# A change to a kernel

A Trainium2 kernel in raw Bass. Each change is traced through the code before it is run; then its result is given, and at the end why.

## The inputs

From the reference program:

~~~python
kernel_name = 'mk_adaln_d1_jaxref_r8_2f5bc7'
~~~

The reference program's inputs, by name, type and shape:

~~~text
L0_attn_x: float32 [16, 256, 128]
L0_attn_W_DQ: float32 [128, 32]
L0_attn_W_UQ: float32 [32, 128]
L0_attn_W_QR: float32 [32, 64]
L0_attn_W_DKV: float32 [128, 32]
L0_attn_W_UK: float32 [32, 128]
L0_attn_W_UV: float32 [32, 128]
L0_attn_W_KR: float32 [128, 4]
L0_attn_W_O: float32 [128, 128]
L0_ffn_norm_weight: float32 [128]
L0_ffn_router_weight: float32 [8, 128]
L0_ffn_gate_up_weight: float32 [8, 704, 128]
L0_ffn_down_weight: float32 [8, 128, 352]
L0_ffn_residual_alpha: float32 []
L0_c: float32 [16, 128]
L0_wmod: float32 [128, 768]
~~~

## The kernel

This version passes the check below. Parts that the changes do not touch are left out, as marked.

~~~python
import math
import numpy as np
import concourse.bass as bass
from concourse import mybir
from contextlib import ExitStack
B, S, D = 16, 256, 128
P = 128
T = S // P
H, DH, DR, DL = 16, 8, 4, 32
DQK = DH + DR
E, HID = 8, 352
HW = 3 * P
NT = B * T
NTOK = B * S
SG = 8
STATS_AFTER = {-1: 1, 0: 2, 1: 3}
LN_EPS, RMS_EPS = 1e-5, 1e-6
SC = 1.0 / math.sqrt(DQK)
E_HI = float(np.exp(np.float32(80.0) * np.float32(SC)))
E_LO = float(np.exp(np.float32(-80.0) * np.float32(SC)))
HG = 8
QR = HG * DQK
NG = H // HG
COMBOS = [(0, 0), (0, 1), (1, 0), (0, 2), (2, 0), (1, 1)]
NC = len(COMBOS)
STAGES = (-3, -2, -1, 0, 1, 2, 3)
KST = 96
NPAIR = H // 2
VW = 32
QBLK = NTOK // P + 1
QROWS = QBLK * P
DUMMY = E * QBLK
NBLK = (2 * NTOK) // P + E - 1
PAYW = D + 2
PADID = 1 << 20
C_ID, C_UT, C_ONE, C_MASK, C_TRIG, C_SIGN = 0, 128, 256, 384, 512, 1024
C_IOTA = C_SIGN + NG * QR
C_BASE0 = C_IOTA + E
C_ID0 = C_BASE0 + E
C_BLK = C_ID0 + 4
C_PAD = C_BLK + NBLK
CW = C_PAD + PAYW
W_A, W_B, W_QA, W_QB, W_K, W_V, W_O, W_R = 0, 128, 256, 448, 640, 832, 960, 1088
W_NW, W_AL, W_CT, WW = 1096, 1097, 1098, 1114
def adaln_kernel(nc, x, consts, wsmall, wmod, gup, down, out):
    fp32, bf16 = mybir.dt.float32, mybir.dt.bfloat16
    i32, u32 = mybir.dt.int32, mybir.dt.uint32
    ALU, ACT, AX = mybir.AluOpType, mybir.ActivationFunctionType, mybir.AxisListType
    queue = nc.dram_tensor("queue", [(DUMMY + 1) * P, PAYW], fp32).ap()
    ydram = nc.dram_tensor("ydram", [2 * NTOK, D], fp32).ap()
    qdram = nc.dram_tensor("qdram", [2, 3, QR, NG * S], bf16).ap()
    kdram = nc.dram_tensor("kdram", [2, 3, QR, NG * S], bf16).ap()
    modrow = nc.dram_tensor("modrow", [B, 5 * D], fp32).ap()
    ctx = ExitStack()
    with ctx:
        def sb(name, shape, dt=fp32):
            return ctx.enter_context(nc.sbuf_tensor(name, shape, dt))
        def sem(name):
            return ctx.enter_context(nc.semaphore(name))
        cst = sb("cst", [P, CW])
        ws = sb("ws", [P, WW])
        wm = sb("wm", [P, 6 * D])
        xall = sb("xall", [P, NT * D])
# ... lines 64 to 91 left out
        stq = sb("stq", [P, 2, H, S], bf16)
        stk = sb("stk", [P, 2, H, S], bf16)
        va = sb("va", [P, 2, T, H * VW])
        pt = sb("pt", [P, NPAIR, 2, 2 * S])
        ot = sb("ot", [P, 4, S])
        rden = sb("rden", [P, T, H])
        at = sb("at", [P, T, H * DH])
# ... lines 99 to 112 left out
        pl = sb("pl", [P, 2, T, 2, PAYW])
# ... lines 114 to 128 left out
        SCB = [ctx.enter_context(nc.psum_tensor(f"SC{n}", [P, 2, 512], fp32)) for n in range(2)]
        OB, FA, FB, BK = (ctx.enter_context(nc.psum_tensor(n, [P, 512], fp32)) for n in ("OB", "FA", "FB", "BK"))
# ... lines 131 to 144 left out
        bc_in, scat = [s["bc_in0"], s["bc_in1"]], [s["scat0"], s["scat1"]]
        DMA = 16
        def need(eng, sm, value):
            if isinstance(value, int) and value <= 0:
                return
            eng.wait_ge(sm, value)
        def apart(eng):
            eng.wait_ge(s["cst_in"], DMA)
        def schedule(eng, emit):
            def stages(i):
                return [0 <= i - behind < B for behind in STAGES]
            for i in range(-3, 4):
                emit((0, i), *stages(i))
            with eng.Fori(2, 6) as j:
                emit((j, 0), *stages(4))
                emit((j, 1), *stages(5))
            for i in range(12, B + 3):
                emit((0, i), *stages(i))
        def batches(i):
            return [(i[0], i[1] - behind) for behind in STAGES]
        def num(b):
            return 2 * b[0] + b[1]
        def peeled(i):
            return num(i) if isinstance(i[0], int) else None
        def par(b):
            return b[1] % 2
        def half(b):
            return b[0] + b[1] // 2
        def xtile(b, t=0, n=T):
            if isinstance(b[0], int):
                return slice((num(b) * T + t) * D, (num(b) * T + t + n) * D)
            return bass.ds(b[0] * (2 * T * D) + (b[1] * T + t) * D, n * D)
        def col(b, n=1):
            if isinstance(b[0], int):
                return slice(num(b) * n, num(b) * n + n)
            return bass.ds(b[0] * (2 * n) + b[1] * n, n)
        NE1 = E - 1
        XBUF = 8
        UNR2 = XBUF
        M0, M1 = 2, (NBLK - 2) // UNR2
        cnt = sb("cnt", [P, E])
        cnti = sb("cnti", [P, E], i32)
        nbf = sb("nbf", [P, E])
        bend = sb("bend", [P, E])
        padi = sb("padi", [1, E], i32)
        wrow = sb("wrow", [P, E])
        ge = sb("ge", [1, NBLK, E])
        gw = sb("gw", [1, NBLK, NE1])
        bf_ = sb("bf_", [1, 3, NBLK])
        bi = sb("bi", [1, 2, NBLK], i32)
        xb = sb("xb", [P, XBUF, PAYW])
        xTs = sb("xTs", [P, 2, P])
        sg = sb("sg", [P, 2, HW])
        hidT = sb("hidT", [P, 2, HW])
        wgu = sb("wgu", [P, 2, 2, HW])
        ysb = sb("ysb", [P, XBUF, D])
        gba = pt[:, 0:2, :, :].rearrange("p s h c -> p (s h c)").rearrange("p (b d) -> p b d", d=D)
        NCH = 8
        TCH = NT // NCH
        ybuf = [st[:, :, :, :].rearrange("p a h n -> p (a h n)").bitcast(fp32) for st in (stq, stk)]
        GUB, XP, YP = SCB, (OB, FA), (FB, BK)
        names2 = """table_step table_ready pad_ready padded z_wgu wgu_ready gba_in xt_done xts_ready gu_done
            sg_ready hid_ready y_done y_ready yin0 yin1 yin2 yin3 yin4 yin5 yin6 yin7
            sum1 sum2 sum3 out_done""".split()
        s.update({n: sem(n) for n in names2})
        xb_in = [sem(f"xb_in{n}") for n in range(XBUF)]
        yscat = [sem(f"yscat{n}") for n in range(XBUF)]
        def nb_(k):
            return UNR2 * k[0] + k[1]
        def slot(k):
            return k[1] % XBUF
        def uses(k):
            return k[0] + k[1] // XBUF
        def block_steps(eng, step):
            step((0, -2), True, False, False)
            step((0, -1), True, True, False)
            step((0, 0), True, True, False)
            for n in range(1, M0 * UNR2):
                step((0, n), True, True, True)
            with eng.Fori(M0, M1) as m:
                for n in range(UNR2):
                    step((m, n), True, True, True)
            for n in range(M1 * UNR2, NBLK - 2):
                step((0, n), True, True, True)
            step((0, NBLK - 2), False, True, True)
            step((0, NBLK - 1), False, False, True)
            step((0, NBLK), False, False, True)
        REGS, LOADED = 8, 4
        def expert_registers(eng):
            experts = [eng.alloc_register(f"expert{n}") for n in range(REGS)]
            def load(k):
                n = LOADED if not isinstance(k[0], int) else min(LOADED, NBLK - nb_(k))
                if n <= 0:
                    return
                at = slice(nb_(k), nb_(k) + n) if isinstance(k[0], int) else bass.ds(k[0] * UNR2 + k[1], n)
                eng.reg_load([experts[(k[1] + c) % REGS] for c in range(n)], bi[0:1, 0, at])
            def expert(b):
                return nc.snap(experts[b[1] % REGS]).with_bounds(min_val=0, max_val=E - 1)
            return load, expert
        def plus(k, n):
            return (k[0], k[1] + n)
        block = ctx.enter_context(nc.Block())
        @block.sync
        def _(sp):
# ... lines 249 to 252 left out
            sp.dma_start(wm[:, :], wmod).then_inc(s["wm_in"], DMA)
            sp.dma_start(cst[:, :], consts).then_inc(s["cst_in"], DMA)
            for n in range(1, 4):
                sp.dma_start(xs[:, 8 * n:8 * n + 8, :], xv[:, 8 * n:8 * n + 8, :]).then_inc(s["x_in"], DMA)
            sp.wait_ge(s["mrow_ready"], 1)
            sp.dma_start(modrow, mrow[:, :]).then_inc(s["modrow_out"], DMA)
            sp.wait_ge(s["cst_in"], DMA)
            sp.dma_start(queue[DUMMY * P:(DUMMY + 1) * P, :], cst[:, C_PAD:C_PAD + PAYW]).then_inc(s["dummy_out"], DMA)
            sp.wait_ge(s["modrow_out"], DMA)
            sp.wait_ge(s["z_stack"], 4)
            def load_bc(a):
                need(sp, s["base_ready"], num(a) - 1)
                src = modrow[col(a), 0:4 * D].to_broadcast([P, 4 * D])
                sp.dma_start(bc[:, par(a), :], src).then_inc(bc_in[par(a)], DMA)
            def part_out(parts, dram, ready, written, f):
                apart(sp)
                for r in ready:
                    need(sp, s[r], num(f) + 1)
                need(sp, s["pv_done"], 4 * num(f) - 7)
                sp.dma_start(dram[par(f)].rearrange("s q n -> q s n"), parts[:, :, :]).then_inc(s[written], DMA)
            def stack(dram, dst, arrived, written, side, f):
                need(sp, s[written], DMA * num(f) + DMA)
                need(sp, s["sc_done"], NPAIR * num(f) - NPAIR)
                for n, combo in enumerate(COMBOS):
                    sp.dma_start(dst[n * DQK:(n + 1) * DQK, par(f), :, :],
                                 dram[par(f), combo[side]].rearrange("(r h) (g n) -> r (h g) n", h=HG, g=NG))\
                      .then_inc(arrived[par(f)], DMA)
            def emit(i, pre, front, vproj, attn, back, norm, route):
                g, f, v, a, r, u, q = batches(i)
                if front:
                    part_out(ks, kdram, ("k1_ready", "k2_ready", "k3_ready"), "k_out", f)
                    part_out(qs, qdram, ("q1_ready", "q2_ready", "q3_ready"), "q_out", f)
                if attn:
                    load_bc(a)
                if front:
                    stack(kdram, stk, stk_in, "k_out", 1, f)
                    stack(qdram, stq, stq_in, "q_out", 0, f)
                if peeled(i) == B - 1:
                    sp.dma_start(gu[:, :], gup).then_inc(s["w_in"], DMA)
                    sp.dma_start(dn[:, :], down).then_inc(s["w_in"], DMA)
            schedule(sp, emit)
            sp.wait_ge(s["pad_ready"], 1)
            _, rows = nc.values_load_multi_w_load_instructions(
                padi[0:1, :], engines=[mybir.EngineType.SP], min_val=0, max_val=DUMMY * P - P)
            for row in rows:
                sp.dma_start(queue[bass.ds(row, P), :], cst[:, C_PAD:C_PAD + PAYW]).then_inc(s["padded"], DMA)
            def load(k, count, ready=lambda: None):
                first = nb_(k)
                at = slice(first, first + count) if isinstance(k[0], int) else bass.ds(k[0] * UNR2, count)
                apart(sp)
                _, rows = nc.values_load_multi_w_load_instructions(
                    bi[0:1, 1, at], engines=[mybir.EngineType.SP], min_val=0, max_val=DUMMY * P)
                ready()
                for n, row in enumerate(rows):
                    b = plus(k, n)
                    need(sp, yscat[slot(b)], uses(b) * DMA)
                    sp.dma_start(xb[:, slot(b), :], queue[bass.ds(row, P), :]).then_inc(xb_in[slot(b)], DMA)
            def queues_written():
                sp.wait_ge(scat[0], B // 2 * 4 * DMA)
                sp.wait_ge(scat[1], B // 2 * 4 * DMA)
                sp.wait_ge(s["dummy_out"], DMA)
                sp.wait_ge(s["padded"], E * DMA)
            sp.wait_ge(s["table_ready"], 1)
            load((0, 0), UNR2, queues_written)
            sp.wait_ge(s["pv_done"], 4 * B)
            gb_rows = modrow[:, 4 * D:5 * D].rearrange("(o b) d -> o b d", o=1)
            sp.dma_start(gba[:, :, :], gb_rows.to_broadcast([P, B, D])).then_inc(s["gba_in"], DMA)
            with sp.Fori(1, M1) as m:
                load((m, 0), UNR2)
            load((M1, 0), NBLK - M1 * UNR2)
            for n in range(XBUF):
                sp.wait_ge(yscat[n], (NBLK - n + XBUF - 1) // XBUF * DMA)
            yv = ydram.rearrange("(k n p) d -> p k n d", p=P, k=2)
            ov = out.rearrange("b (t p) d -> p (b t) d", p=P)
            for n in range(NCH):
                for k in range(2):
                    sp.dma_start(ybuf[k][:, n * TCH * D:(n + 1) * TCH * D].rearrange("p (t d) -> p t d", d=D),
                                 yv[:, k, n * TCH:(n + 1) * TCH, :]).then_inc(s[f"yin{n}"], DMA)
            for n in range(NCH):
                sp.wait_ge(s["sum3"], n + 1)
                sp.dma_start(ov[:, n * TCH:(n + 1) * TCH, :],
                             xall[:, n * TCH * D:(n + 1) * TCH * D].rearrange("p (t d) -> p t d", d=D))\
                  .then_inc(s["out_done"], DMA)
            sp.wait_ge(s["out_done"], NCH * DMA)
        @block.tensor
        def _(pe):
            mm = nc.tensor.matmul
            pe.wait_ge(s["sil_ready"], 1)
            pe.wait_ge(s["wm_in"], DMA)
            mm(OB[:, 0:B], wm[:, 0:D], scT[:, :], start=True, stop=True)
# ... lines 343 to 345 left out
            def scores(a, p):
                if p == 0:
                    need(pe, stq_in[par(a)], (half(a) + 1) * (DMA * NC))
                    need(pe, stk_in[par(a)], (half(a) + 1) * (DMA * NC))
                need(pe, s["exp_done"], NPAIR * num(a) + (p - 1))
                for hh in range(2):
                    h = 2 * p + hh
                    dst = SCB[p % 2][:, hh, :]
                    mm(dst[:, 0:S], stk[0:KST, par(a), h, 0:P], stq[0:KST, par(a), h, 0:S], start=True, stop=True)
                    last = mm(dst[:, S:S + P], stk[0:KST, par(a), h, P:S], stq[0:KST, par(a), h, P:S],
                              start=True, stop=True)
                last.then_inc(s["sc_done"], 1)
            def modulation_left():
                pe.wait_ge(s["modt_ready"], 1)
                pe.wait_ge(s["mrow_ready"], 1)
                pe.wait_ge(s["bf_ready"], 2)
            def values(a, g):
# ... lines 363 to 369 left out
                for kt in range(T):
                    for n in range(4):
                        h = 4 * g + n
                        src = pt[:, h // 2, h % 2, 0:S] if kt == 0 else pt[:, h // 2, h % 2, S:S + P]
                        last = mm(OB[VW * n:VW * n + VW, (g % 2) * S + kt * P:(g % 2) * S + S],
                                  va[:, par(a), kt, h * VW:(h + 1) * VW], src, start=(kt == 0), stop=(kt == 1))
                last.then_inc(s["pv_done"], 1)
            def emit(i, pre, front, vproj, attn, back, norm, route):
                g, f, v, a, r, u, q = batches(i)
# ... lines 379 to 433 left out
                if route:
# ... lines 435 to 438 left out
                    R = FB[:, 0:3 * E]
# ... lines 440 to 495 left out
            def step(k, x, g, d):
                if g:
                    b = plus(k, 1)
                    need(pe, s["wgu_ready"], nb_(b) + 1)
                    need(pe, s["xts_ready"], nb_(b) + 1)
                    need(pe, s["hid_ready"], nb_(b) - 1)
                    for n in range(2):
                        for c in range(3):
                            last = mm(GUB[b[1] % 2][:, n, c * P:(c + 1) * P], wgu[:, b[1] % 2, n, c * P:(c + 1) * P],
                                      xTs[:, b[1] % 2, :], start=True, stop=True)
                    last.then_inc(s["gu_done"], 1)
                if x:
                    b = plus(k, 2)
                    need(pe, xb_in[slot(b)], (uses(b) + 1) * DMA)
                    need(pe, s["xts_ready"], nb_(b) - 1)
                    nc.tensor.transpose(XP[b[1] % 2][:, 0:P], xb[:, slot(b), 0:D], ident).then_inc(s["xt_done"], 1)
                if d:
                    b = plus(k, -1)
                    need(pe, s["hid_ready"], nb_(b) + 1)
                    need(pe, s["y_ready"], nb_(b) - 1)
                    e = expert(b)
                    for n in range(3):
                        last = mm(YP[b[1] % 2][:, 0:D], hidT[:, b[1] % 2, n * P:(n + 1) * P],
                                  dn[:, bass.ds(e * (3 * D) + n * D, D)], start=(n == 0), stop=(n == 2))
                    last.then_inc(s["y_done"], 1)
                if k[1] % LOADED == LOADED - 1 and k[1] > 0:
                    load_experts(plus(k, 2))
# ... lines 523 to 528 left out
            def exps(a, p):
                need(act, s["sc_done"], NPAIR * num(a) + (p + 1))
                need(act, s["pv_done"], 4 * num(a) + (p // 2 - 3))
                af(pt[:, p, :, 0:S + P], SCB[p % 2][:, :, 0:S + P], ACT.Exp, scale=SC)\
                    .then_inc(s["exp_done"], 1)
            def copy_out(a, hf):
                need(act, s["pv_done"], 4 * num(a) + (2 * hf + 2))
                need(act, s["ot_done"], num(a))
                af(ot[:, 2 * hf:2 * hf + 2, :].rearrange("p g n -> p (g n)"), OB[:, :], ACT.Copy)\
                    .then_inc(s["o_ready"], 1)
            def normalise(g):
                groups = {0: 1, SG // T: 2, SG // T + 2: NT // SG}
                if peeled(g) in groups:
                    act.wait_ge(s["shift1_ready"], groups[peeled(g)])
                need(act, s["xT_done"], num(g))
                for t in range(T):
                    cols = slice(num(g) * T + t, num(g) * T + t + 1) if isinstance(g[0], int) else \
                        bass.ds(g[0] * (2 * T) + g[1] * T + t, 1)
                    last = af(xn[:, t * D:(t + 1) * D], xall[:, xtile(g, t, 1)], ACT.Identity,
                              scale=rstd1[:, cols], bias=shift1[:, cols])
                last.then_inc(s["xn_ready"], 1)
# ... lines 550 to 633 left out
            def step(k, x, g, d):
                if x:
                    b = plus(k, 2)
                    need(act, s["gu_done"], nb_(b) - 1)
                    af(wgu[:, b[1] % 2, :, 0:HID],
                       gu[:, bass.ds(expert(b) * (2 * HID), 2 * HID)].rearrange("p (n h) -> p n h", n=2), ACT.Copy,
                       scale=ws[:, W_NW:W_NW + 1]).then_inc(s["wgu_ready"], 1)
                if g:
                    b = plus(k, 1)
                    need(act, s["gu_done"], nb_(b) + 1)
                    need(act, s["hid_ready"], nb_(b) - 1)
                    af(sg[:, b[1] % 2, :], GUB[b[1] % 2][:, 0, 0:HW], ACT.Silu).then_inc(s["sg_ready"], 1)
                if k[1] % LOADED == LOADED - 2 and k[1] > 0:
                    load_experts(plus(k, 3))
            block_steps(act, step)
        @block.vector
        def _(dve):
            V = nc.vector
# ... lines 652 to 692 left out
            for src, dst in ((0, 0), (3, 3)):
# ... lines 694 to 698 left out
                stt(out=mabs[:, :], in0=g_in, scalar=2.0, in1=mabs[:, :], op0=ALU.mult, op1=ALU.max)\
                    .then_inc(s["mod_step"], 1)
                dve.wait_ge(s["mod_step"], step + 2)
                stt(out=mrow[:, dst * D:(dst + 1) * D], in0=mabs[:, :], scalar=0.5, in1=msgn[:, :],
                    op0=ALU.max, op1=ALU.mult).then_inc(s["mod_step"], 1)
                step += 3
            dve.wait_ge(s["mod_step"], step)
            ts(mrow[:, 4 * D:5 * D], mrow[:, 3 * D:4 * D], alpha[0:B, :], None, ALU.mult).then_inc(s["mrow_ready"], 1)
            def clip(a, p):
                need(dve, s["exp_done"], NPAIR * num(a) + (p + 1))
                diag = pt[:, p, :, :].rearrange("p h (n c) -> p (h n) c", c=2 * P)[:, :, 0:P]
                stt(out=diag, in0=diag, scalar=E_LO, in1=mask4[:, :, :], op0=ALU.max, op1=ALU.min)
                off = pt[:, p, :, P:2 * P]
                ts(off, off, E_LO, E_HI, ALU.max, ALU.min).then_inc(s["clip_done"], 1)
            def emit(i, pre, front, vproj, attn, back, norm, route):
                g, f, v, a, r, u, q = batches(i)
# ... lines 715 to 749 left out
                if route:
# ... lines 751 to 756 left out
                    need(dve, s["dest_ready"], num(q))
                    ts(den[:, :], ex[:, par(q), :], 1.0, None, ALU.add).then_inc(s["den_ready"], 1)
                    need(dve, s["pos_ready"], num(q) + 1)
                    tt(base[:, :], rank[:, 2 * E:3 * E], base[:, :], ALU.add).then_inc(s["bank_free"], 1)
                if front:
                    need(dve, s["k1_ready"], num(f) + 1)
                    need(dve, s["k2_ready"], num(f))
                    need(dve, s["k3_ready"], num(f))
                    tt(rk[:, :], FA[0:QR, :], ks[:, 0, :], ALU.subtract).then_inc(s["rk_ready"], 1)
                if attn:
                    clip(a, 5)
                if back:
                    need(dve, s["wo_done"], num(r) + 1)
                    tt(xall[:, xtile(r)], BK[:, S:S + T * D], xall[:, xtile(r)], ALU.add).then_inc(s["x2_ready"], 1)
                if route:
                    ohq = oh[:, par(q), :, :, :]
# ... lines 773 to 777 left out
                    need(dve, s["den_ready"], num(q) + 1)
                    V.reciprocal(pl[:, par(q), :, 0, D], den[:, :]).then_inc(s["c0_ready"], 1)
                if front:
                    need(dve, s["q1_ready"], num(f) + 1)
                    need(dve, s["q2_ready"], num(f))
                    need(dve, s["q3_ready"], num(f))
                    tt(rq[:, :], FB[0:QR, :], qs[:, 0, :], ALU.subtract).then_inc(s["rq_ready"], 1)
                if back:
                    apart(dve)
# ... lines 787 to 799 left out
                    need(dve, s["ve2_ready"], num(r))
                    for t in range(T):
                        last = V.bn_aggr(mv2[:, t, :], st2[:, t, :])
                    last.then_inc(s["mv2_ready"], 1)
                if route:
                    need(dve, s["c0_ready"], num(q) + 1)
                    tt(pl[:, par(q), :, 1, D], ex[:, par(q), :], pl[:, par(q), :, 0, D], ALU.mult)
                    cp(pl[:, par(q), :, :, D + 1].bitcast(i32), idf[:, :].rearrange("p (t k) -> p t k", k=2))\
                        .then_inc(s["id_ready"], 1)
                    need(dve, s["destf_ready"], num(q) + 1)
                    cp(dest[:, par(q), :], destf[:, :]).then_inc(s["dest_ready"], 1)
                if back:
                    need(dve, s["mv2_ready"], num(r) + 1)
# ... lines 813 to 830 left out
                if route:
                    need(dve, s["id_ready"], num(q) + 1)
                    ts(idf[:, :], idf[:, :], float(S), None, ALU.add).then_inc(s["base_init"], 1)
                if norm:
                    apart(dve)
# ... lines 836 to 839 left out
                    need(dve, s["ex_ready"], num(u))
                    tt(dif[:, :], mx[:, :, 1], mx[:, :, 0], ALU.subtract).then_inc(s["dif_ready"], 1)
                    need(dve, s["mi_ready"], num(u) + 1)
                    cp(mif[:, :, :], mi[:, :, 0:2]).then_inc(s["mif_ready"], 1)
                    need(dve, s["mif_ready"], num(u) + 1)
                    ohr = oh[:, par(u), :, :, :]
# ... lines 846 to 858 left out
            V = nc.vector
            tt, ts, stt, cp = V.tensor_tensor, V.tensor_scalar, V.scalar_tensor_tensor, V.tensor_copy
            steps = [0]
            def chain(ins):
                steps[0] += 1
                ins.then_inc(s["table_step"], 1)
                dve.wait_ge(s["table_step"], steps[0])
            dve.wait_ge(s["bank_free"], B)
            cp(padi[:, :], base[0:1, :]).then_inc(s["pad_ready"], 1)
            tt(cnt[:, :], base[:, :], cst[:, C_BASE0:C_BASE0 + E], ALU.subtract)
            chain(V.memset(wrow[:, :], 1.0))
# ... lines 870 to 873 left out
            J = cst[0:1, C_BLK:C_BLK + NBLK]
# ... lines 875 to 879 left out
                     wrow[0:1, 0:NE1].rearrange("p (o e) -> p o e", o=1).to_broadcast([1, NBLK, NE1]), ALU.mult))
            chain(V.tensor_reduce(bf_[:, 1, :], gw[:, :, :], AX.X, ALU.add))
            chain(tt(bf_[:, 1, :], bf_[:, 1, :], J, ALU.add))
            chain(ts(bf_[:, 2, :], bf_[:, 1, :], -1.0, float(DUMMY), ALU.mult, ALU.add))
            chain(tt(bf_[:, 2, :], bf_[:, 2, :], ge[:, :, NE1], ALU.mult))
            chain(tt(bf_[:, 1, :], bf_[:, 1, :], bf_[:, 2, :], ALU.add))
            cp(bi[:, 0, :], bf_[:, 0, :])
            ts(bi[:, 1, :], bf_[:, 1, :], float(P), None, ALU.mult).then_inc(s["table_ready"], 1)
            def step(k, x, g, d):
                if x:
                    b = plus(k, 2)
                    need(dve, s["xt_done"], nb_(b) + 1)
                    need(dve, s["gu_done"], nb_(b) - 1)
                    cp(xTs[:, b[1] % 2, :], XP[b[1] % 2][:, 0:P]).then_inc(s["xts_ready"], 1)
                if g:
                    b = plus(k, 1)
                    need(dve, s["sg_ready"], nb_(b) + 1)
                    need(dve, s["y_done"], nb_(b) - 1)
                    tt(hidT[:, b[1] % 2, :], sg[:, b[1] % 2, :], GUB[b[1] % 2][:, 1, 0:HW], ALU.mult)\
                        .then_inc(s["hid_ready"], 1)
                if d:
                    b = plus(k, -1)
                    need(dve, s["y_done"], nb_(b) + 1)
                    need(dve, yscat[slot(b)], uses(b) * DMA)
                    ts(ysb[:, slot(b), :], YP[b[1] % 2][:, 0:D], xb[:, slot(b), D:D + 1], None, ALU.mult)\
                        .then_inc(s["y_ready"], 1)
            block_steps(dve, step)
            dve.wait_ge(s["gba_in"], DMA)
            bch = TCH // T
            for n in range(NCH):
                dve.wait_ge(s[f"yin{n}"], 2 * DMA)
                c0, c1 = n * TCH * D, (n + 1) * TCH * D
                tt(ybuf[0][:, c0:c1], ybuf[0][:, c0:c1], ybuf[1][:, c0:c1], ALU.add).then_inc(s["sum1"], 1)
                dve.wait_ge(s["sum1"], n + 1)
                for m in range(bch):
                    y = ybuf[0][:, c0 + m * T * D:c0 + (m + 1) * T * D].rearrange("p (t d) -> p t d", d=D)
                    last = tt(y, y, gba[:, n * bch + m:n * bch + m + 1, :].to_broadcast([P, T, D]), ALU.mult)
                last.then_inc(s["sum2"], 1)
        @block.gpsimd
        def _(pool):
            G = nc.gpsimd
            G.memset(epst[:, 0:T], LN_EPS)
            G.memset(epst[:, T:2 * T], RMS_EPS)
            G.memset(mhalf[:, :], -0.5).then_inc(s["z_half"], 1)
            pool.wait_ge(s["z_half"], 1)
            def finish_stats(m):
                grp = slice(m * SG, (m + 1) * SG)
                pool.wait_ge(s["mv1_ready"], m + 1)
                G.tensor_tensor(rstd1[:, grp], var1[:, grp], mhalf[:, 0:SG], ALU.pow).then_inc(s["rstd1_ready"], 1)
                pool.wait_ge(s["rstd1_ready"], m + 1)
                G.tensor_tensor(shift1[:, grp], nmean1[:, grp], rstd1[:, grp], ALU.mult)\
                    .then_inc(s["shift1_ready"], 1)
            finish_stats(0)
            pool.wait_ge(s["shift1_ready"], 1)
            for st in (stq, stk):
                for par_ in range(2):
                    G.memset(st[64:KST, par_, :, :].rearrange("p h n -> p (h n)").bitcast(fp32), 0.0)\
                        .then_inc(s["z_stack"], 1)
            pool.wait_ge(s["z_stack"], 4)
            G.memset(wgu[:, :, :, HID:HW], 0.0).then_inc(s["z_wgu"], 1)
            G.memset(va[:, :, :, :], 1.0).then_inc(s["z_va"], 1)
            pool.wait_ge(s["z_va"], 1)
            def emit(i, pre, front, vproj, attn, back, norm, route):
                g, f, v, a, r, u, q = batches(i)
                if norm:
                    need(pool, s["ss_ready"], 2 * num(u) + 2)
                    G.tensor_tensor(ve3[:, :], ss[:, :], epst[:, T:2 * T], ALU.add)\
                        .then_inc(s["ve3_ready"], 1)
                    need(pool, s["ve3_ready"], num(u) + 1)
                    need(pool, s["lg_ready"], num(u))
                    need(pool, s["pl_ready"], num(u))
                    G.tensor_tensor(rstd3[:, :], ve3[:, :], mhalf[:, 0:T], ALU.pow).then_inc(s["rstd3_ready"], 1)
                    for t in range(T):
                        last = G.tensor_tensor(gbh[:, t, :], h2[:, t, :], bc[:, par(u), 3 * D:4 * D], ALU.mult)
                    last.then_inc(s["gbh_ready"], 1)
                if back:
                    need(pool, bc_in[par(r)], (half(r) + 1) * DMA)
                    need(pool, s["wo_done"], num(r))
                    G.tensor_tensor(wog[:, :], ws[:, W_O:W_O + D], bc[:, par(r), 0:D], ALU.mult)\
                        .then_inc(s["wog_ready"], 1)
                if norm:
                    need(pool, s["gbh_ready"], num(u) + 1)
                    G.tensor_tensor(xall[:, xtile(u)], xall[:, xtile(u)], gbh[:, :, :].rearrange("p t d -> p (t d)"),
                                    ALU.add).then_inc(s["base_ready"], 1)
                if front:
                    need(pool, s["k2_ready"], num(f) + 1)
                    G.tensor_tensor(ks[:, 2, :], rk[:, :], ks[:, 1, :], ALU.subtract).then_inc(s["k3_ready"], 1)
                    need(pool, s["q2_ready"], num(f) + 1)
                    G.tensor_tensor(qs[:, 2, :], rq[:, :], qs[:, 1, :], ALU.subtract).then_inc(s["q3_ready"], 1)
                if back:
                    need(pool, s["mv2_ready"], num(r) + 1)
                    G.tensor_tensor(ve2[:, :], mv2[:, :, 1], epst[:, 0:T], ALU.add).then_inc(s["ve2_ready"], 1)
                    need(pool, s["ve2_ready"], num(r) + 1)
                    need(pool, s["h2_ready"], num(r))
                    G.tensor_tensor(rstd2[:, :], ve2[:, :], mhalf[:, 0:T], ALU.pow).then_inc(s["rstd2_ready"], 1)
                if route:
                    apart(pool)
                    need(pool, s["dest_ready"], num(q) + 1)
                    need(pool, s["pl_ready"], num(q) + 1)
                    for t in range(T):
                        for k in range(2):
                            G.indirect_dma_start(
                                queue, bass.IndirectOffsetOnAxis(dest[:, par(q), 2 * t + k:2 * t + k + 1], 0),
                                pl[:, par(q), t, k, :], None).then_inc(scat[par(q)], DMA)
                if peeled(i) in STATS_AFTER:
                    finish_stats(STATS_AFTER[peeled(i)])
            schedule(pool, emit)
            G = nc.gpsimd
            below = G.to_reg(2 * NTOK - 2)
            bound = pool.alloc_register("bound")
            def step(k, x, g, d):
                if not d:
                    return
                b = plus(k, -1)
                need(pool, s["y_ready"], nb_(b) + 1)
                pool.reg_add(bound, below, 1)
                G.indirect_dma_start(ydram, bass.IndirectOffsetOnAxis(xb[:, slot(b), D + 1:D + 2].bitcast(u32), 0),
                                     ysb[:, slot(b), :], None, bounds_check=bound, oob_is_err=False)\
                 .then_inc(yscat[slot(b)], DMA)
            block_steps(pool, step)
            pool.wait_ge(s["base_ready"], B)
            for n in range(NCH):
                pool.wait_ge(s["sum2"], n + 1)
                c0, c1 = n * TCH * D, (n + 1) * TCH * D
                G.tensor_tensor(xall[:, c0:c1], xall[:, c0:c1], ybuf[0][:, c0:c1], ALU.add).then_inc(s["sum3"], 1)
def host_constants():
    c = np.zeros((P, CW), np.float32)
    p = np.arange(P)
    c[:, C_ID:C_ID + P] = np.eye(P)
    c[:, C_UT:C_UT + P] = p[:, None] < p[None, :]
    c[:, C_ONE:C_ONE + P] = 1.0
    c[:, C_MASK:C_MASK + P] = np.where(p[None, :] >= p[:, None], np.float32(E_HI), 0.0)
    inv = np.float32(10000.0) ** (-np.arange(0, DR, 2, dtype=np.float32) / np.float32(DR))
    ang = np.arange(S, dtype=np.float32)[:, None] * inv
    cos, sin = np.cos(ang).T, np.sin(ang).T
    for n, row in enumerate((cos[0], sin[0], cos[1], sin[1])):
        c[n * DL:(n + 1) * DL, C_TRIG:C_TRIG + S] = row
    second = slice(C_TRIG + S, C_TRIG + 2 * S)
    c[0:DL, second] = 1.0
    for d in range(DR):
        c[DL + d, second] = cos[d // 2]
        c[DL + DR + d, second] = sin[d // 2] * (1.0 if d % 2 else -1.0)
    c[2 * DL:3 * DL, second] = 1.0
    sign = np.ones((P, NG, DQK, HG), np.float32)
    sign[DL:2 * DL, :, DH, :] = -1.0
    sign[3 * DL:4 * DL, :, DH + 2, :] = -1.0
    c[:, C_SIGN:C_SIGN + NG * QR] = sign.reshape(P, -1)
    c[:, C_IOTA:C_IOTA + E] = np.arange(E)
    c[:, C_BASE0:C_BASE0 + E] = np.arange(E) * QROWS
    for t in range(T):
        for k in range(2):
            c[:, C_ID0 + 2 * t + k] = k * NTOK + t * P + p
    c[:, C_BLK:C_BLK + NBLK] = np.arange(NBLK)
    c[:, C_PAD + D + 1] = np.full(P, PADID, np.int32).view(np.float32)
    return c
def host_layout(a):
    w = np.zeros((P, WW), np.float32)
    dq, uq, qr = a["L0_attn_W_DQ"], a["L0_attn_W_UQ"], a["L0_attn_W_QR"]
    for n in range(4):
        w[:, W_A + n * DL:W_A + (n + 1) * DL] = dq
    w[:, W_B:W_B + DL] = a["L0_attn_W_DKV"]
    w[:, W_B + DL:W_B + DL + DR] = a["L0_attn_W_KR"]
    w[:, W_B + DL + DR:W_B + DL + 2 * DR] = a["L0_attn_W_KR"][:, [1, 0, 3, 2]]
    w[:, W_B + 2 * DL:W_B + 3 * DL] = dq
    qa = np.zeros((P, NG, DQK, HG), np.float32)
    q4 = qr.reshape(DL, HG, NG, DR).transpose(0, 2, 1, 3)
    for freq in range(2):
        c_rows = slice(2 * freq * DL, (2 * freq + 1) * DL)
        s_rows = slice((2 * freq + 1) * DL, (2 * freq + 2) * DL)
        for d in range(2):
            qa[c_rows, :, DH + 2 * freq + d, :] = q4[:, :, :, 2 * freq + d]
            qa[s_rows, :, DH + 2 * freq + d, :] = q4[:, :, :, 2 * freq + 1 - d]
    w[:, W_QA:W_QA + NG * QR] = qa.reshape(P, -1)
    qb = np.zeros((P, NG, DQK, HG), np.float32)
    qb[2 * DL:3 * DL, :, 0:DH, :] = uq.reshape(DL, HG, NG, DH).transpose(0, 2, 3, 1)
    w[:, W_QB:W_QB + NG * QR] = qb.reshape(P, -1)
    kb = np.zeros((P, NG, DQK, HG), np.float32)
    kb[0:DL, :, 0:DH, :] = a["L0_attn_W_UK"].reshape(DL, HG, NG, DH).transpose(0, 2, 3, 1)
    for d in range(DR):
        kb[DL + d, :, DH + d, :] = 1.0
        kb[DL + DR + d, :, DH + d, :] = 1.0
    w[:, W_K:W_K + NG * QR] = kb.reshape(P, -1)
    w[0:DL, W_V:W_V + H * DH] = a["L0_attn_W_UV"]
    w[:, W_O:W_O + D] = a["L0_attn_W_O"]
    w[:, W_R:W_R + E] = a["L0_ffn_router_weight"].T
    w[:, W_NW] = a["L0_ffn_norm_weight"]
    w[:, W_AL] = a["L0_ffn_residual_alpha"]
    w[:, W_CT:W_CT + B] = a["L0_c"].T
    gup = np.ascontiguousarray(a["L0_ffn_gate_up_weight"].transpose(2, 0, 1).reshape(P, E * 2 * HID))
    dn = np.zeros((E, 3 * P, D), np.float32)
    dn[:, 0:HID, :] = a["L0_ffn_down_weight"].transpose(0, 2, 1)
    dn = np.ascontiguousarray(dn.reshape(E, 3, P, D).transpose(2, 0, 1, 3).reshape(P, E * 3 * D))
    return w, gup, dn
def kernel(**inputs):
    import concourse.bacc as bacc
    from concourse.bass_utils import run_bass_kernel_spmd
    a = {k: np.asarray(v) for k, v in inputs.items()}
    w, gup, dn = host_layout(a)
    arrays = {"x": np.ascontiguousarray(a["L0_attn_x"]), "consts": host_constants(), "wsmall": w,
              "wmod": np.ascontiguousarray(a["L0_wmod"]), "gup": gup, "down": dn}
    nc = bacc.Bacc("TRN2", target_bir_lowering=False, num_devices=1)
    args = [nc.dram_tensor(n, v.shape, mybir.dt.float32, kind="ExternalInput").ap() for n, v in arrays.items()]
    out = nc.dram_tensor("out", (B, S, D), mybir.dt.float32, kind="ExternalOutput").ap()
    adaln_kernel(nc, *args, out)
    r = run_bass_kernel_spmd(nc, [arrays], core_ids=[0])
    return r.results[0]["out"]
~~~

## The check

Each version is built for the chip and then run in the instruction-level simulator with its race detector on. The run must end, and the outputs must be finite and agree with the reference within bounds. A version can fail by a data race, a semaphore race, a deadlock, NaN or inf, wrong values, a read of memory that it has not written, or a refusal by the build. The simulator fills memory that was never written with NaN and refuses most reads of bytes that still belong to an earlier tile. The race detector takes semaphore waits and drains, with what follows from them, as order. Queue order serves between TensorE's matmuls and transposes, except in the row-tile case below; on another engine it does not order a compute instruction's write after an earlier compute instruction's read, whatever the distance. It also counts as data races, when nothing orders them, two engines on one PSUM bank and 32-partition quadrant, reads included; two matmuls from different row tiles of one tiling mode into one bank and quadrant; and two Pool instructions in which different Q7 cores both read or both write the same 16 partitions, the cores being counted from each operand's start partition. A wait on an engine's compute instruction covers its earlier compute instructions. Most reads of SBUF or PSUM bytes last written under another tensor's name are refused, padding included.

## Change 1, to the kernel above

~~~diff
--- before.py
+++ after.py
@@ -27,18 +27,19 @@
 KST = 96
 NPAIR = H // 2
 VW = 32
+XBUF = 8
 QBLK = NTOK // P + 1
 QROWS = QBLK * P
 DUMMY = E * QBLK
 NBLK = (2 * NTOK) // P + E - 1
-PAYW = D + 2
-PADID = 1 << 20
+PAYW = 2 * D + 2
 C_ID, C_UT, C_ONE, C_MASK, C_TRIG, C_SIGN = 0, 128, 256, 384, 512, 1024
 C_IOTA = C_SIGN + NG * QR
 C_BASE0 = C_IOTA + E
 C_ID0 = C_BASE0 + E
 C_BLK = C_ID0 + 4
-C_PAD = C_BLK + NBLK
+C_USE = C_BLK + NBLK
+C_PAD = C_USE + NBLK
 CW = C_PAD + PAYW
 W_A, W_B, W_QA, W_QB, W_K, W_V, W_O, W_R = 0, 128, 256, 448, 640, 832, 960, 1088
 W_NW, W_AL, W_CT, WW = 1096, 1097, 1098, 1114
@@ -47,7 +48,6 @@
     i32, u32 = mybir.dt.int32, mybir.dt.uint32
     ALU, ACT, AX = mybir.AluOpType, mybir.ActivationFunctionType, mybir.AxisListType
     queue = nc.dram_tensor("queue", [(DUMMY + 1) * P, PAYW], fp32).ap()
-    ydram = nc.dram_tensor("ydram", [2 * NTOK, D], fp32).ap()
     qdram = nc.dram_tensor("qdram", [2, 3, QR, NG * S], bf16).ap()
     kdram = nc.dram_tensor("kdram", [2, 3, QR, NG * S], bf16).ap()
     modrow = nc.dram_tensor("modrow", [B, 5 * D], fp32).ap()
@@ -179,7 +179,6 @@
                 return slice(num(b) * n, num(b) * n + n)
             return bass.ds(b[0] * (2 * n) + b[1] * n, n)
         NE1 = E - 1
-        XBUF = 8
         UNR2 = XBUF
         M0, M1 = 2, (NBLK - 2) // UNR2
         cnt = sb("cnt", [P, E])
@@ -191,22 +190,21 @@
         ge = sb("ge", [1, NBLK, E])
         gw = sb("gw", [1, NBLK, NE1])
         bf_ = sb("bf_", [1, 3, NBLK])
-        bi = sb("bi", [1, 2, NBLK], i32)
+        bi = sb("bi", [1, 3, NBLK], i32)
+        bh = sb("bh", [1, 3, NBLK])
         xb = sb("xb", [P, XBUF, PAYW])
-        xTs = sb("xTs", [P, 2, P])
-        sg = sb("sg", [P, 2, HW])
-        hidT = sb("hidT", [P, 2, HW])
         wgu = sb("wgu", [P, 2, 2, HW])
-        ysb = sb("ysb", [P, XBUF, D])
-        gba = pt[:, 0:2, :, :].rearrange("p s h c -> p (s h c)").rearrange("p (b d) -> p b d", d=D)
-        NCH = 8
-        TCH = NT // NCH
-        ybuf = [st[:, :, :, :].rearrange("p a h n -> p (a h n)").bitcast(fp32) for st in (stq, stk)]
+        flat = pt[:, :, :, :].rearrange("p a b c -> p (a b c)")
+        xTs = flat[:, 0:2 * P].rearrange("p (n c) -> p n c", n=2)
+        sg, hidT = (flat[:, 2 * P + 2 * HW * n:2 * P + 2 * HW * (n + 1)].rearrange("p (n c) -> p n c", n=2)
+                    for n in range(2))
+        ysb = flat[:, 2 * P + 4 * HW:2 * P + 4 * HW + XBUF * D].rearrange("p (n c) -> p n c", n=XBUF)
         GUB, XP, YP = SCB, (OB, FA), (FB, BK)
-        names2 = """table_step table_ready pad_ready padded z_wgu wgu_ready gba_in xt_done xts_ready gu_done
-            sg_ready hid_ready y_done y_ready yin0 yin1 yin2 yin3 yin4 yin5 yin6 yin7
-            sum1 sum2 sum3 out_done""".split()
+        names2 = """table_step table_ready pad_ready padded z_wgu wgu_ready xt_done xts_ready gu_done
+            sg_ready hid_ready y_done y_ready
+            rows_out gb_in0 gb_in1""".split()
         s.update({n: sem(n) for n in names2})
+        gb_in = [s["gb_in0"], s["gb_in1"]]
         xb_in = [sem(f"xb_in{n}") for n in range(XBUF)]
         yscat = [sem(f"yscat{n}") for n in range(XBUF)]
         def nb_(k):
@@ -258,6 +256,8 @@
             sp.dma_start(modrow, mrow[:, :]).then_inc(s["modrow_out"], DMA)
             sp.wait_ge(s["cst_in"], DMA)
             sp.dma_start(queue[DUMMY * P:(DUMMY + 1) * P, :], cst[:, C_PAD:C_PAD + PAYW]).then_inc(s["dummy_out"], DMA)
+            out_rows = out.rearrange("(n p) d -> p n d", p=P)
+            sp.dma_start(out_rows[:, NT, :], cst[:, C_PAD:C_PAD + D]).then_inc(s["rows_out"], DMA)
             sp.wait_ge(s["modrow_out"], DMA)
             sp.wait_ge(s["z_stack"], 4)
             def load_bc(a):
@@ -277,6 +277,14 @@
                     sp.dma_start(dst[n * DQK:(n + 1) * DQK, par(f), :, :],
                                  dram[par(f), combo[side]].rearrange("(r h) (g n) -> r (h g) n", h=HG, g=NG))\
                       .then_inc(arrived[par(f)], DMA)
+            def rows_out(u):
+                need(sp, s["base_ready"], num(u) + 1)
+                sp.dma_start(out_rows[:, col(u, T), :],
+                             xall[:, xtile(u)].rearrange("p (t d) -> p t d", d=D)).then_inc(s["rows_out"], DMA)
+                need(sp, scat[par(u)], half(u) * (DMA * 4))
+                row = modrow[col(u), 4 * D:5 * D].rearrange("(o b) d -> o b d", o=1)
+                sp.dma_start(pl[:, par(u), :, :, D + 2:].rearrange("p t k d -> p (t k) d"),
+                             row.to_broadcast([P, 2 * T, D])).then_inc(gb_in[par(u)], DMA)
             def emit(i, pre, front, vproj, attn, back, norm, route):
                 g, f, v, a, r, u, q = batches(i)
                 if front:
@@ -287,6 +295,8 @@
                 if front:
                     stack(kdram, stk, stk_in, "k_out", 1, f)
                     stack(qdram, stq, stq_in, "q_out", 0, f)
+                if norm:
+                    rows_out(u)
                 if peeled(i) == B - 1:
                     sp.dma_start(gu[:, :], gup).then_inc(s["w_in"], DMA)
                     sp.dma_start(dn[:, :], down).then_inc(s["w_in"], DMA)
@@ -314,26 +324,11 @@
                 sp.wait_ge(s["padded"], E * DMA)
             sp.wait_ge(s["table_ready"], 1)
             load((0, 0), UNR2, queues_written)
-            sp.wait_ge(s["pv_done"], 4 * B)
-            gb_rows = modrow[:, 4 * D:5 * D].rearrange("(o b) d -> o b d", o=1)
-            sp.dma_start(gba[:, :, :], gb_rows.to_broadcast([P, B, D])).then_inc(s["gba_in"], DMA)
             with sp.Fori(1, M1) as m:
                 load((m, 0), UNR2)
             load((M1, 0), NBLK - M1 * UNR2)
             for n in range(XBUF):
                 sp.wait_ge(yscat[n], (NBLK - n + XBUF - 1) // XBUF * DMA)
-            yv = ydram.rearrange("(k n p) d -> p k n d", p=P, k=2)
-            ov = out.rearrange("b (t p) d -> p (b t) d", p=P)
-            for n in range(NCH):
-                for k in range(2):
-                    sp.dma_start(ybuf[k][:, n * TCH * D:(n + 1) * TCH * D].rearrange("p (t d) -> p t d", d=D),
-                                 yv[:, k, n * TCH:(n + 1) * TCH, :]).then_inc(s[f"yin{n}"], DMA)
-            for n in range(NCH):
-                sp.wait_ge(s["sum3"], n + 1)
-                sp.dma_start(ov[:, n * TCH:(n + 1) * TCH, :],
-                             xall[:, n * TCH * D:(n + 1) * TCH * D].rearrange("p (t d) -> p t d", d=D))\
-                  .then_inc(s["out_done"], DMA)
-            sp.wait_ge(s["out_done"], NCH * DMA)
         @block.tensor
         def _(pe):
             mm = nc.tensor.matmul
@@ -803,6 +798,7 @@
                     last.then_inc(s["mv2_ready"], 1)
                 if route:
                     need(dve, s["c0_ready"], num(q) + 1)
+                    need(dve, gb_in[par(q)], (half(q) + 1) * DMA)
                     tt(pl[:, par(q), :, 1, D], ex[:, par(q), :], pl[:, par(q), :, 0, D], ALU.mult)
                     cp(pl[:, par(q), :, :, D + 1].bitcast(i32), idf[:, :].rearrange("p (t k) -> p t k", k=2))\
                         .then_inc(s["id_ready"], 1)
@@ -883,6 +879,13 @@
             chain(ts(bf_[:, 2, :], bf_[:, 1, :], -1.0, float(DUMMY), ALU.mult, ALU.add))
             chain(tt(bf_[:, 2, :], bf_[:, 2, :], ge[:, :, NE1], ALU.mult))
             chain(tt(bf_[:, 1, :], bf_[:, 1, :], bf_[:, 2, :], ALU.add))
+            chain(tt(bh[:, 0, :], bf_[:, 0, :], ge[:, :, NE1], ALU.add))
+            cp(bh[:, 1, 0:1], ge[:, 0:1, NE1])
+            chain(tt(bh[:, 1, 1:NBLK], bh[:, 0, 1:NBLK], bh[:, 0, 0:NBLK - 1], ALU.is_gt))
+            chain(tt(bh[:, 1, :], bh[:, 1, :], ge[:, :, NE1], ALU.max))
+            chain(stt(out=bh[:, 2, :], in0=bh[:, 1, :], scalar=float(DMA), in1=cst[0:1, C_USE:C_USE + NBLK],
+                      op0=ALU.mult, op1=ALU.add))
+            ts(bi[:, 2, :], bh[:, 2, :], 1.0, None, ALU.max)
             cp(bi[:, 0, :], bf_[:, 0, :])
             ts(bi[:, 1, :], bf_[:, 1, :], float(P), None, ALU.mult).then_inc(s["table_ready"], 1)
             def step(k, x, g, d):
@@ -901,20 +904,10 @@
                     b = plus(k, -1)
                     need(dve, s["y_done"], nb_(b) + 1)
                     need(dve, yscat[slot(b)], uses(b) * DMA)
-                    ts(ysb[:, slot(b), :], YP[b[1] % 2][:, 0:D], xb[:, slot(b), D:D + 1], None, ALU.mult)\
+                    stt(out=ysb[:, slot(b), :], in0=YP[b[1] % 2][:, 0:D], scalar=xb[:, slot(b), D:D + 1],
+                        in1=xb[:, slot(b), D + 2:2 * D + 2], op0=ALU.mult, op1=ALU.mult)\
                         .then_inc(s["y_ready"], 1)
             block_steps(dve, step)
-            dve.wait_ge(s["gba_in"], DMA)
-            bch = TCH // T
-            for n in range(NCH):
-                dve.wait_ge(s[f"yin{n}"], 2 * DMA)
-                c0, c1 = n * TCH * D, (n + 1) * TCH * D
-                tt(ybuf[0][:, c0:c1], ybuf[0][:, c0:c1], ybuf[1][:, c0:c1], ALU.add).then_inc(s["sum1"], 1)
-                dve.wait_ge(s["sum1"], n + 1)
-                for m in range(bch):
-                    y = ybuf[0][:, c0 + m * T * D:c0 + (m + 1) * T * D].rearrange("p (t d) -> p t d", d=D)
-                    last = tt(y, y, gba[:, n * bch + m:n * bch + m + 1, :].to_broadcast([P, T, D]), ALU.mult)
-                last.then_inc(s["sum2"], 1)
         @block.gpsimd
         def _(pool):
             G = nc.gpsimd
@@ -985,23 +978,32 @@
                     finish_stats(STATS_AFTER[peeled(i)])
             schedule(pool, emit)
             G = nc.gpsimd
-            below = G.to_reg(2 * NTOK - 2)
-            bound = pool.alloc_register("bound")
-            def step(k, x, g, d):
-                if not d:
-                    return
-                b = plus(k, -1)
+            pool.wait_ge(s["rows_out"], (B + 1) * DMA)
+            below, bound = G.to_reg(NTOK + P - 2), pool.alloc_register("bound")
+            def landed(k, count):
+                at = slice(nb_(k), nb_(k) + count) if isinstance(k[0], int) else bass.ds(k[0] * UNR2, count)
+                apart(pool)
+                _, counts = nc.values_load_multi_w_load_instructions(
+                    bi[0:1, 2, at], engines=[mybir.EngineType.Pool], min_val=1, max_val=DMA * (NBLK // XBUF + 1))
+                return counts
+            def add_rows(b, before):
                 need(pool, s["y_ready"], nb_(b) + 1)
+                if not isinstance(b[0], int) or nb_(b) >= 2:
+                    need(pool, yscat[slot(plus(b, -2))], (uses(plus(b, -2)) + 1) * DMA)
+                if not isinstance(b[0], int) or nb_(b) >= 1:
+                    pool.wait_ge(yscat[slot(plus(b, -1))], before)
                 pool.reg_add(bound, below, 1)
-                G.indirect_dma_start(ydram, bass.IndirectOffsetOnAxis(xb[:, slot(b), D + 1:D + 2].bitcast(u32), 0),
-                                     ysb[:, slot(b), :], None, bounds_check=bound, oob_is_err=False)\
+                G.indirect_dma_start(out, bass.IndirectOffsetOnAxis(xb[:, slot(b), D + 1:D + 2].bitcast(u32), 0),
+                                     ysb[:, slot(b), :], None, bounds_check=bound, compute_op=ALU.add)\
                  .then_inc(yscat[slot(b)], DMA)
-            block_steps(pool, step)
-            pool.wait_ge(s["base_ready"], B)
-            for n in range(NCH):
-                pool.wait_ge(s["sum2"], n + 1)
-                c0, c1 = n * TCH * D, (n + 1) * TCH * D
-                G.tensor_tensor(xall[:, c0:c1], xall[:, c0:c1], ybuf[0][:, c0:c1], ALU.add).then_inc(s["sum3"], 1)
+            pool.wait_ge(s["table_ready"], 1)
+            for n, before in enumerate(landed((0, 0), UNR2)):
+                add_rows((0, n), before)
+            with pool.Fori(1, M1) as m:
+                for n, before in enumerate(landed((m, 0), UNR2)):
+                    add_rows((m, n), before)
+            for n, before in enumerate(landed((M1, 0), NBLK - M1 * UNR2)):
+                add_rows((0, M1 * UNR2 + n), before)
 def host_constants():
     c = np.zeros((P, CW), np.float32)
     p = np.arange(P)
@@ -1028,9 +1030,10 @@
     c[:, C_BASE0:C_BASE0 + E] = np.arange(E) * QROWS
     for t in range(T):
         for k in range(2):
-            c[:, C_ID0 + 2 * t + k] = k * NTOK + t * P + p
+            c[:, C_ID0 + 2 * t + k] = t * P + p
     c[:, C_BLK:C_BLK + NBLK] = np.arange(NBLK)
-    c[:, C_PAD + D + 1] = np.full(P, PADID, np.int32).view(np.float32)
+    c[:, C_USE:C_USE + NBLK] = np.maximum(np.arange(NBLK) - 1, 0) // XBUF * 16
+    c[:, C_PAD + D + 1] = (NTOK + p).astype(np.int32).view(np.float32)
     return c
 def host_layout(a):
     w = np.zeros((P, WW), np.float32)
@@ -1079,7 +1082,7 @@
               "wmod": np.ascontiguousarray(a["L0_wmod"]), "gup": gup, "down": dn}
     nc = bacc.Bacc("TRN2", target_bir_lowering=False, num_devices=1)
     args = [nc.dram_tensor(n, v.shape, mybir.dt.float32, kind="ExternalInput").ap() for n, v in arrays.items()]
-    out = nc.dram_tensor("out", (B, S, D), mybir.dt.float32, kind="ExternalOutput").ap()
+    out = nc.dram_tensor("out", (NTOK + P, D), mybir.dt.float32, kind="ExternalOutput").ap()
     adaln_kernel(nc, *args, out)
     r = run_bass_kernel_spmd(nc, [arrays], core_ids=[0])
-    return r.results[0]["out"]
+    return r.results[0]["out"][0:NTOK].reshape(B, S, D)
~~~

### Trace

1. The diff, in order.
 - Constants: `PAYW` 130 → 258, `C_USE` added, `C_PAD` moved, `PADID` and `ydram` dropped.
 - Tensors: `bi` has three rows and `bh` is new. `xTs`, `sg`, `hidT`, `ysb` become views of `pt`. `gba` and `ybuf` go. New semaphores are `rows_out`, `gb_in0`, `gb_in1`.
 - SP: zeroes the 33rd row tile of `out`. Per batch it stores `xall` into `out` and broadcasts the alpha row into `pl[..., D+2:]`. The final loads and stores go.
 - DVE: a wait on `gb_in`, a wait-count table in `bh` and `bi[:, 2]`, and `stt` for `ysb`. The final sums go.
 - Pool: `landed` and `add_rows` scatter with accumulate into `out`.
 - Host: both ids of a token are now the same, pad ids are NTOK+p, and `out` has NTOK+P rows.

2. Views on `pt`. It has 8·2·512 = 8192 elements per partition. `xTs` takes 0..255, `sg` 256..1023, `hidT` 1024..1791, `ysb` 1792..2815. They are disjoint and inside, and the tensor name stays `pt`, so the foreign-name refusal does not arise.
 Can block-phase writes meet attention accesses? DVE writes `xTs` after `xt_done`, which PE raises behind its `values` reads. ACT writes `sg` after `gu_done`, and PE's gate matmuls waited for `xts_ready`, which follows every DVE clip. `hidT` follows `sg_ready`, so ACT's exps are covered, and `ysb` follows `y_done`. Closed by those waits; the PE lines between are partly left out.

3. Space: growth is cst 199·4 = 796, pl 4096, xb 4096, bi 284, bh 852, together 10124 bytes. Removed are 1024 + 3072 + 3072 + 4096 = 11264. Net use falls.

4. `rows_out(u)`, u = i-2. It waits `base_ready >= num(u)+1`, raised by the Pool add that completes `xall[:, xtile(u)]`. No printed line writes that tile afterwards, since the final Pool sum is gone.
 Row tiles: u=0 gives 0:2, u=15 gives 30:32, and the zero tile is index 32 of 33. (NTOK+P)/P = 33, so all rows are initialised. The semaphore total is 16 batches + 1 = 17·16 = `(B + 1) * DMA`.

5. The broadcast into `pl`. Could it overwrite the payload of u-2 still being scattered? The wait is `scat[par(u)] >= half(u)*64`. Each batch makes T·2 = 4 scatters of 16. For u=4, half is 2, thus 128, batches 0 and 2 both landed. Closed.
 Does the scatter of q see these bytes? DVE waits `gb_in[par(q)] >= (half(q)+1)*16` before the ops that lead to `dest_ready`, and Pool waits `dest_ready`. DVE writes columns D and D+1, SP writes D+2..2D+1, so those are disjoint.

6. Deadlock through the new wait? DVE in emit i waits for a DMA SP issues in emit i-1. That SP emit needs `base_ready >= i-2`, scores and k/q splits of emit i-1, and scatters of emit i-2. Where SP emit i-1 has `attn`, its `load_bc` already demanded `base_ready >= i-2`. Nothing needs DVE's emit i. For q=15 at i=18, SP issued at i=17, inside the schedule. No cycle.

7. The table. `bh0 = expert + past_end`; `bh1[0] = ge[0]`, others `bh0[n] > bh0[n-1]`, then max with past_end. The unchained `cp` of element 0 is covered by the chained `tt` behind it, which writes elements 1..70.
 `bh2 = 16*flag + C_USE[n]`, with C_USE = max(n-1,0)//8·16. n=1, flag 1: 16. n=9, flag 1: 16+16 = 32, and block 8 is the second use of slot 0, full at 32. n=70: 128+16 = 144, equal to max_val 16·(71//8+1) = 144. `bi[2]` precedes the instruction that raises `table_ready`, and Pool waits for it.
 All within bounds.

8. Flag 0 with n ≤ 8 gives 0, raised to 1 by the max. Does a wait for 1 on `yscat[slot(n-1)]` hang or mix increments? Block n-1 has been issued by Pool just before, so it will pass. Only that first DMA raises the semaphore, since slot reuse comes later in the same queue. The Trainium skill's DMA page says an intermediate value proves no bytes landed, but no data depends on this wait. Harmless, though a strict checker could look at it.

9. Accumulate ordering. The skill's DMA rules say an accumulate loses a concurrent write to the same bytes. Block n waits for n-2 at 16·(uses+1), so everything up to n-2 has landed by induction.
 Can n-1 share a row? With the same expert, a token occurs once per expert, so rows differ. Pads occur only in an expert's last block, and the next block then has a higher expert or is past the end, flag 1, which waits fully. Consecutive dummy blocks have flag 1 through the max. An empty expert makes the index jump by more than one, and `is_gt` still fires.
 Within one DMA: pads come from fewer than 128 consecutive rows with ids NTOK+p, and a dummy has all 128, each unique. The rule against repeated indices is met.

10. Loop indices. M1 = 69//8 = 8: blocks 0..7, 8..63, then 7 from 64. For (m,0), minus 2 gives slot 6 and uses m-1, thus a wait for 16m; at m=1 block 6 needs 16, right. For (0,64), minus 1 is slot 7, uses 7, while `bi[2]` holds 63//8·16 = 112, +16 = 128 with flag 1, eight uses of slot 7. Right.

11. Bound: 4096+128-2+1 = 4223, the last pad row. Pads add YP·0·0 = 0 to zeroed rows. Pool waits `rows_out` at 272, so adds follow all stores. Accumulate goes out from Pool, which the DMA page allows.

12. The new `stt` takes one PSUM input, a [P,1] SBUF scalar and one SBUF tensor, legal for VectorE. `xb` was loaded 258 wide, and y_done covers `xb_in` through PE. SP refills a slot only after its `yscat` count. Value: y·weight·(alpha row), summed over both experts, equals the old (y1+y2)·gba plus base.

13. End: SP waits every `yscat` for its last use: slot 0 has 9 uses = 144, (71+7)//8 = 9; slot 7 has 8, (64+7)... (71-7+7)//8 = 8. Output complete.

14. No step ends in a failure. The riskiest access is the accumulating scatter with two blocks in flight, closed by `pool.wait_ge(yscat[slot(plus(b, -1))], before)` at expert changes and by the n-2 wait. Residual doubt is the partial wait for 1 and build acceptance of extra register values. The forecast is a pass.

Verdict before the run: it passes the check (chance of passing: 80 in 100).

### Result

The version failed with a semaphore race.

~~~text
SemaphoreRace: Pool (I-7028) waits for semaphore $221 yscat0 >= 1, which can be met part-way through Pool (I-7025) (incremented it to 16): on hardware the wait may pass before all of it has landed.
~~~

## Trying a fix

Step 8 found it: block 1, flag 0, gets 1 from `ALU.max`. Pool I-7028 waits `yscat0 >= 1`, inside the increment to 16 of block 0's scatter, I-7025. The floor must be `DMA`, a whole completion; from block 9 on the table already holds multiples of 16.

~~~diff
--- before.py
+++ after.py
@@ -886,5 +886,5 @@
             chain(stt(out=bh[:, 2, :], in0=bh[:, 1, :], scalar=float(DMA), in1=cst[0:1, C_USE:C_USE + NBLK],
                       op0=ALU.mult, op1=ALU.add))
-            ts(bi[:, 2, :], bh[:, 2, :], 1.0, None, ALU.max)
+            ts(bi[:, 2, :], bh[:, 2, :], float(DMA), None, ALU.max)
             cp(bi[:, 0, :], bf_[:, 0, :])
             ts(bi[:, 1, :], bf_[:, 1, :], float(P), None, ALU.mult).then_inc(s["table_ready"], 1)
@@ -985,5 +985,5 @@
                 apart(pool)
                 _, counts = nc.values_load_multi_w_load_instructions(
-                    bi[0:1, 2, at], engines=[mybir.EngineType.Pool], min_val=1, max_val=DMA * (NBLK // XBUF + 1))
+                    bi[0:1, 2, at], engines=[mybir.EngineType.Pool], min_val=DMA, max_val=DMA * (NBLK // XBUF + 1))
                 return counts
             def add_rows(b, before):
~~~

Blocks 1 to 8 now wait for the full 16 of the scatter before them, already issued, so no wait can hang. Every later value is a multiple of 16, from 16 to 144, and matches a completed use. The next use of a slot is ordered behind the earlier one by the DVE wait on `yscat`. Space is unchanged. The remaining risk is that two accumulates in flight from block 9 on are taken for a data race on `out`. Chance of passing: 77 in 100.

The patched version passed the check.

The run confirms that the race is gone and that overlapping accumulates from block 9 on are not refused; the patched version was not run on a chip. The cure holds, but adds order the data did not need: in blocks 1 to 8 a block of the same expert no longer overlaps the scatter before it. The try's "The floor must be `DMA`" is too strong: a floor and `min_val` of 0 ask for no part of a completion either and might keep that overlap, untested. Both hunks ran together, so `min_val=DMA` is not proven needed.

## Why change 1 failed

The Trainium skill's DMA page gives the rule: the engines post their +1 separately, and only the full 16 means that all data landed. Before the change no wait on `yscat` in the printed code broke it: Pool scattered into separate rows of `ydram` with no wait on `yscat` between scatters, and the SP and DVE waits on `yscat` used `uses(b) * DMA` or, at the end, the number of uses times `DMA`, always whole completions.

On a chip the partial wait can pass early, but by the code nothing needs it. Consecutive blocks of one expert hold different rows, expert changes and dummy blocks wait fully, and block n-2 is always waited for in full. So only the checker objects; the chip case is not run.

The trace in hindsight. Step 8 found the exact place and closed it wrongly: "no data depends on this wait. Harmless, though a strict checker could look at it". It closed the wait by damage to data, although a semaphore race is a failure of its own in the check. It assumed that a single DMA raising the semaphore left nothing to race, while its own citation on intermediate values should have kept the question open. Step 14 named "the partial wait for 1" as residual doubt and still forecast a pass.

Step 7 checked the top of the range (144) and declared all within bounds, without asking whether every count was a multiple of 16.

The space sums of step 3, the slot values of step 10 and the final counts 9 and 8 of step 13 recount correctly, though step 13 prints one garbled expression. The disjoint-row argument of step 9 holds for the data as far as the printed lines show (those that fill `ge` and `destf` are left out), and the patched version's pass agrees with it, but it does not excuse the wait.

To carry over. When wait counts for a DMA semaphore come from a computed table, list every value it can yield, clamps and filler values included. Any value above 0 that is not a multiple of 16 while a DMA that it can count is in flight on that semaphore is a semaphore race here, even if no data relies on the wait. A multiple of 16 is not enough by itself: an increment that the wait does not count must be ordered after the wait, or after the increments that it counts. Here the DVE wait on `yscat` orders each use of a slot behind the one before.
